# A change to a kernel

A Trainium2 kernel in raw Bass. Each change is traced through the code before it is run; then its result is given, and at the end why.

## The inputs

The reference program's inputs, by name, type and shape:

~~~text
L0_attn_x: float32 [16, 512, 256]
L0_attn_W_in: float32 [512, 256]
L0_attn_W_state: float32 [128, 256]
L0_attn_W_dt: float32 [128, 256]
L0_attn_b_dt: float32 [128]
L0_attn_A_log: float32 [128]
L0_attn_W_C: float32 [256, 128]
L0_attn_D: float32 [256]
L0_attn_W_out: float32 [256, 256]
L0_ffn_W_r: float32 [256, 256]
L0_ffn_W_k: float32 [256, 256]
L0_ffn_W_v: float32 [256, 256]
L0_ffn_mu_r: float32 [256]
L0_ffn_mu_k: float32 [256]
L0_c: float32 [16, 256]
L0_wmod: float32 [256, 1536]
~~~

## The kernel

This version passes the check below. Parts that the changes do not touch are left out, as marked.

~~~python
from contextlib import ExitStack
import numpy as np
import concourse.bass as bass
from concourse import mybir
F32 = mybir.dt.float32
F32R = mybir.dt.float32r
BF16 = mybir.dt.bfloat16
ALU = mybir.AluOpType
ACT = mybir.ActivationFunctionType
P = 128
EPS = 1e-5
RATE_EPS = 1e-4
DT_MAX = 10.0
GATE_MIN = 0.25
def before(eng, sem, count):
    if count > 0:
        eng.wait_ge(sem, count)
def adaln_block(nc, x_tok_d, x_ch_d, w_d, wmod_d, c_d, cols_d, ident_d, out_d):
    NB, T, C = x_tok_d.shape
    CH = C // P
    TT = T // P
    NS = P
    EXP_MAX = float(np.expm1(DT_MAX))
    with ExitStack() as ctx:
        def sb(name, shape, dt=F32):
            return ctx.enter_context(nc.sbuf_tensor(name, shape, dt))
        def sem(name):
            return ctx.enter_context(nc.semaphore(name))
        def sems(name, n=CH):
            return [sem(f"{name}{i}") for i in range(n)]
        w_in = sb("w_in", [P, w_d.shape[1]])
        w_early = w_in[:, 0:CH * 3 * C].rearrange("p (c n) -> p c n", c=CH)
        w_late = w_in[:, CH * 3 * C:CH * 7 * C].rearrange("p (c n) -> p c n", c=CH)
        w_y = w_in[:, CH * 7 * C:]
        IN_U, DT_STATE, GATE = 0, C, C + 2 * NS
        MIX_K, MIX_R, MIX_V, OUT = 0, C, 2 * C, 3 * C
# ... lines 37 to 40 left out
        wl_hi = sb("wl_hi", [P, CH, 4 * C], F32R)
        wy_hi = sb("wy_hi", [P, C], F32R)
        wy_lo = sb("wy_lo", [P, C], F32R)
        wl_lo = sb("wl_lo", [P, CH, 4 * C], F32R)
        ident = sb("ident", [P, P])
# ... lines 46 to 55 left out
        half_neg = sb("half_neg", [P, TT])
# ... lines 57 to 59 left out
        KEY, REC = 0, 1
        x_tok = sb("x_tok", [P, 3, TT, C])
        x_ch = sb("x_ch", [P, 2, CH, T])
        x1 = sb("x1", [P, 3, CH, T])
        stats1 = sb("stats1", [P, 2, TT, 6])
        mv1 = sb("mv1", [P, 2, TT, 2])
        spread1 = sb("spread1", [P, 2, 2, TT])
        rstd1 = sb("rstd1", [P, 2, TT])
        shift1 = sb("shift1", [P, 2, TT])
        xn1 = sb("xn1", [P, TT, C])
        stats2 = sb("stats2", [P, 2, TT, 6])
# ... lines 71 to 76 stand in the diff
        dt = sb("dt", [P, T])
        decay = sb("decay", [P, T])
        state = sb("state", [P, T])
        state_hi = sb("state_hi", [P, T], F32R)
        state_lo = sb("state_lo", [P, T], F32R)
        silu = sb("silu", [P, CH, T])
        z = sb("z", [P, CH, T])
# ... lines 84 to 86 left out
        xk = sb("xk", [P, CH, T])
        xk_hi = sb("xk_hi", [P, CH, T], F32R)
        xk_lo = sb("xk_lo", [P, CH, T], F32R)
        xr = sb("xr", [P, CH, T])
        xr_hi = sb("xr_hi", [P, CH, T], F32R)
        xr_lo = sb("xr_lo", [P, CH, T], F32R)
        k_act = sb("k_act", [P, CH, T])
        k_hi = sb("k_hi", [P, CH, T], F32R)
        k_lo = sb("k_lo", [P, CH, T], F32R)
        r_gate = sb("r_gate", [P, CH, T])
        x2 = wmod[:].rearrange("p a b -> p (a b)")[:, 0:2 * CH * T].rearrange("p (q c t) -> p q c t", q=2, c=CH)
        WHOLE, LAST = 2, NB - 1
        slot = [ctx.enter_context(nc.psum_tensor(f"slot{i}", [P, CH, T], F32)) for i in range(4)]
        ps_front, ps_y = slot[0], slot[0]
        ps_o, ps_r = slot[1], slot[1]
        ps_v = slot[3]
        ps_n = slot[2]
        def ps_h(k):
            return slot[1] if 0 < k <= WHOLE else slot[0]
# ... lines 106 to 112 stand in the diff
        s_wmod, s_wmod2, s_cols, s_c, s_id = sem("wmod_first_in"), sem("wmod_rest_in"), sem("cols_in"), sem("c_in"), sem("ident_in")
        s_xt = sems("x_tok_in", 3)
        s_xc = sems("x_ch_in", 2)
        s_out = sems("x2_out", 2)
        zeros_ok, consts_ok, csilu_ok, front_ps, front_ok = sem("zeros_ok"), sem("consts_ok"), sem("csilu_ok"), sem("front_ps"), sem("front_ok")
        mod1_ps, mod1_ok, mod_ps, mod_ok, mod_step = sem("mod1_ps"), sem("mod1_ok"), sem("mod_ps"), sem("mod_ok"), sem("mod_step")
        rate_step, rate_exp, rate_ln, rate_ok = sem("rate_step"), sem("rate_exp"), sem("rate_ln"), sem("rate_ok")
        wsplit_hi, wsplit_lo = sem("wsplit_hi"), sem("wsplit_lo")
# ... lines 121 to 133 stand in the diff
        hlo_ok, zlo_ok, xklo_ok, xrlo_ok, klo_ok = sems("hlo_ok"), sems("zlo_ok"), sems("xklo_ok"), sems("xrlo_ok"), sems("klo_ok")
        def col(j):
            return cols[:, j:j + 1]
        def mod_at(j, k):
            return mod[:, j, k:k + 1]
        def live(k):
            return 0 <= k < NB
        STEPS = range(3, NB + 4)
        def split(k):
            return WHOLE <= k < LAST
        block = ctx.enter_context(nc.Block())
        @block.sync
        def _(sp):
# ... lines 147 to 163 left out
            for s in range(0, NB + 4):
# ... lines 165 to 169 left out
                if live(d):
                    if d < NB - 1:
                        sp.wait_ge(x2_ok[1], d + 1)
                        sp.wait_ge(x2_ok[0], d + 1)
                        sp.dma_start(out_d[d].rearrange("(c p) t -> p c t", p=P), x2[:, d % 2]).then_inc(s_out[d % 2], 16)
                    else:
                        for c in (0, 1):
                            sp.wait_ge(x2_ok[c], d + 1)
# ... lines 178 to 185 left out
        def _(pe):
            def half(outs, w, at, x, c, first=False, last=False):
                for d, out in enumerate(outs):
                    ins = nc.tensor.matmul(out, w[:, c, at + d * P:at + (d + 1) * P], x[:, c, :], start=first, stop=last)
                return ins
            def to_channels(out, x, tiles=range(TT)):
                for c in range(CH):
                    for t in tiles:
                        last = nc.tensor.transpose(out[:, c, t * P:(t + 1) * P], x[:, t, c * P:(c + 1) * P], ident[:])
                return last
            def modulation(first, n, out):
                for j in range(n):
                    for c in range(CH):
                        last = nc.tensor.matmul(out[:, j * NB:(j + 1) * NB], wmod[:, c, (first + j) * P:(first + j + 1) * P],
# ... lines 200 to 206 left out
            r_out, v_out = [ps_r[:, d, :] for d in range(CH)], [ps_v[:, d, :] for d in range(CH)]
            def first_norm(k):
                pe.wait_ge(xn1a_ok, k + 1)
                pe.wait_ge(xn1b_ok, k + 1)
                if 0 < k <= WHOLE:
                    before(pe, x1_ok[0], k - 1)
                    before(pe, x1_ok[1], k - 1)
                else:
                    before(pe, z_ok[0], k)
                    before(pe, z_ok[1], k)
# ... lines 217 to 222 left out
            def attention_out(k, i):
                pe.wait_ge(h_ok, k + 2)
                pe.wait_ge(z_ok[i], k + 1)
                last = half(o_out, w_late, OUT, z, i, first=(i == 0), last=(i == CH - 1))
                if i == CH - 1:
                    last.then_inc(o_ps, 1)
            def front_high(k):
                for i in range(CH):
                    half(dt_out, wf_hi, 0, h_hi, i, first=(i == 0))
                    half(dt_out, wf_lo, 0, h_hi, i)
                for i in range(CH):
                    half(b_out, wf_hi, NS, h_hi, i, first=(i == 0))
                    half(b_out, wf_lo, NS, h_hi, i)
            def gate_high(k):
                g_out = [ps_gate(k)[:, d, :] for d in range(CH)]
                for i in range(CH):
                    half(g_out, wf_hi, 2 * NS, h_hi, i, first=(i == 0))
# ... lines 240 to 246 left out
            def front_low(k):
                pe.wait_ge(hlo_ok[0], k)
                pe.wait_ge(hlo_ok[1], k)
                half(dt_out, wf_hi, 0, h_lo, 0)
                half(dt_out, wf_hi, 0, h_lo, 1, last=True).then_inc(dt_ps, 1)
                half(b_out, wf_hi, NS, h_lo, 0)
                half(b_out, wf_hi, NS, h_lo, 1, last=True).then_inc(b_ps, 1)
# ... lines 254 to 261 stand in the diff
                    for i in range(CH):
                        last = nc.tensor.transpose(ps_x1(k)[:, t, i * P:(i + 1) * P], x1[:, k % 3, i, t * P:(t + 1) * P], ident[:])
                last.then_inc(t2_ps, 1)
            pe.wait_ge(zeros_ok, 1)
            keep_warm(slot[0][:, 0, :], 10)
            pe.wait_ge(s_w, 16)
            for m in range(CH):
                for c in range(CH):
                    last = nc.tensor.matmul(slot[1][:, m, 0:2 * NS], w_early[:, c, IN_U + m * P:IN_U + (m + 1) * P], w_early[:, c, DT_STATE:DT_STATE + 2 * NS],
# ... lines 271 to 274 left out
            modulation(0, 4, slot[2][:, 0, :]).then_inc(mod1_ps, 1)
            pe.wait_ge(s_id, 16)
            first_norm(0)
            keep_warm(slot[3][:, 0, :], 4)
            pe.wait_ge(front_ok, 1)
            pe.wait_ge(h0_ok, 1)
            half(dt_out, w_front, 0, h[:, 0], 0, first=True)
            pe.wait_ge(h_ok, 1)
            half(dt_out, w_front, 0, h[:, 0], 1, last=True).then_inc(dt_ps, 1)
            half(b_out, w_front, NS, h[:, 0], 0, first=True)
# ... lines 285 to 287 left out
            half(g_out, w_early, GATE, h[:, 0], 0, first=True)
            half(g_out, w_early, GATE, h[:, 0], 1, last=True).then_inc(g_ps, 1)
            pe.wait_ge(s_wmod2, 16)
            modulation(4, 3, slot[2][:, 1, :])
# ... lines 292 to 294 left out
            modulation(7, 5, slot[2][:, 1, 3 * NB:]).then_inc(mod_ps, 1)
# ... lines 296 to 299 left out
            pe.wait_ge(z_ok[1], 1)
# ... lines 301 to 306 left out
            token_stats(0)
# ... lines 308 to 311 left out
            pe.wait_ge(z_ok[0], 2)
            pe.wait_ge(z_ok[1], 2)
            front_high(2)
            pe.wait_ge(xn2a_ok, 1)
            pe.wait_ge(xn2b_ok, 1)
            to_channels(ps_n, xn2).then_inc(t3_ps, 1)
            front_low(2)
            gate_low(2)
            attention_out(1, 0)
# ... lines 321 to 342 stand in the diff
                if live(b) and b > WHOLE:
                    pe.wait_ge(hhi_ok, b)
# ... lines 345 to 358 stand in the diff
                    pe.wait_ge(hlo_ok[0], b)
# ... lines 360 to 366 stand in the diff
                    if not live(c):
                        pe.wait_ge(tanh_ok, d)
                    half(r_out, wl_hi, MIX_R, xr_hi, 0, first=True)
                    half(r_out, wl_lo, MIX_R, xr_hi, 0)
                if live(b) and b > WHOLE:
                    half(b_out, wf_hi, NS, h_lo, 0)
                    half(b_out, wf_hi, NS, h_lo, 1, last=True).then_inc(b_ps, 1)
                if live(b) and b > WHOLE:
                    before(pe, relu_ok, b - 1)
                    gate_high(b)
                if live(d):
                    pe.wait_ge(xrhi_ok[1], d + 1)
                    half(r_out, wl_hi, MIX_R, xr_hi, 1)
                    half(r_out, wl_lo, MIX_R, xr_hi, 1)
                if live(b) and b > WHOLE:
                    gate_low(b)
                if live(d):
                    pe.wait_ge(xrlo_ok[0], d + 1)
                    half(r_out, wl_hi, MIX_R, xr_lo, 0)
# ... lines 386 to 390 left out
                        for i in range(CH):
                            nc.tensor.matmul(ps_y[:, i, :], wy_hi[:, i * P:(i + 1) * P], state_hi[:], start=True, stop=False)
                            nc.tensor.matmul(ps_y[:, i, :], wy_lo[:, i * P:(i + 1) * P], state_hi[:], start=False, stop=False)
                    else:
                        state_out(b)
                if split(b):
                    pe.wait_ge(slo_ok, b - WHOLE + 1)
# ... lines 398 to 404 stand in the diff
                        if b == WHOLE:
                            pe.wait_ge(relu_ok, d + 1)
                    else:
                        pe.wait_ge(relu_ok, d + 1)
                    to_channels(ps_n, xn2, range(0, TT // 2))
# ... lines 410 to 436 stand in the diff
                    before(pe, tanh_ok, d + 1 if live(d) else 0)
                    if split(b):
                        if b == WHOLE:
                            pe.wait_ge(wl_lo_ok, 4)
                        pe.wait_ge(zhi_ok[0], b - WHOLE + 1)
                        half(o_out, wl_hi, OUT, z_hi, 0, first=True)
                        half(o_out, wl_lo, OUT, z_hi, 0)
                    else:
                        pe.wait_ge(z_ok[0], b + 1)
                        half(o_out, w_late, OUT, z, 0, first=True)
                if live(d) and d < LAST:
                    pe.wait_ge(klo_ok[1], d + 1)
                    half(v_out, wl_hi, MIX_V, k_lo, 1, last=True).then_inc(v_ps, 1)
                if split(b):
                    pe.wait_ge(zhi_ok[1], b - WHOLE + 1)
                    half(o_out, wl_hi, OUT, z_hi, 1)
                    half(o_out, wl_lo, OUT, z_hi, 1)
                elif live(b):
                    pe.wait_ge(z_ok[1], b + 1)
                    half(o_out, w_late, OUT, z, 1, last=True).then_inc(o_ps, 1)
        @block.scalar
        def _(act):
            act.dma_start(c_sb[:], c_d).then_inc(s_c, 16)
            act.dma_start(cols[:], cols_d).then_inc(s_cols, 16)
            act.dma_start(ident[:], ident_d).then_inc(s_id, 16)
# ... lines 462 to 465 left out
            nc.scalar.activation(rate[:, 1:2], rate[:, 0:1], ACT.Exp, scale=-1.0).then_inc(rate_exp, 1)
            act.wait_ge(rate_exp, 1)
            nc.scalar.activation(rate[:, 2:3], rate[:, 1:2], ACT.Ln, bias=1.0).then_inc(rate_ln, 1)
            def gate(k):
                act.wait_ge(r_ps, k + 1)
                before(act, rv_ok, k)
                nc.scalar.activation(r_gate[:], ps_r[:], ACT.Tanh, scale=0.5).then_inc(tanh_ok, 1)
            def ln1_apply(k):
                act.wait_ge(shift1_ok, k + 1)
                before(act, t1_ps, k)
                for t in range(TT // 2):
                    last = nc.scalar.activation(xn1[:, t, :], x_tok[:, k % 3, t, :], ACT.Identity,
                                                bias=shift1[:, k % 2, t:t + 1], scale=rstd1[:, k % 2, t:t + 1])
                last.then_inc(xn1a_ok, 1)
            def previous(mix, i, k):
                return nc.scalar.activation(prev[:, mix, i, 1:T + 1], ps_n[:, i, :], ACT.Identity,
                                            bias=mod_at(SHIFT2 + i, k), scale=mix_prev[:, mix, i, k:k + 1])
            def modulated(k, i):
                return nc.scalar.activation(h[:, k % 2, i, :], ps_h(k)[:, i, :], ACT.Identity, bias=mod_at(SHIFT1 + i, k), scale=mod_at(SCALE1 + i, k))
            def rounded_h(k):
                act.wait_ge(h_ok, k + 1)
                before(act, g_ps, k if k > 1 else 0)
                nc.scalar.copy(h_hi[:], h[:, k % 2]).then_inc(hhi_ok, 1)
            def exponential(k):
                act.wait_ge(dt_ps, k + 1)
                nc.scalar.activation(dt[:], ps_front[:, 0, :], ACT.Exp, bias=col(B_DT)).then_inc(e_ok, 1)
            def decays(k):
                act.wait_ge(clip_ok, k + 1)
                nc.scalar.activation(dt[:], dt[:], ACT.Ln, bias=1.0).then_inc(l_ok, 1)
                act.wait_ge(l_ok, k + 1)
                before(act, state_ok, k)
                if k == 0:
                    act.wait_ge(rate_ok, 1)
                nc.scalar.activation(decay[:], dt[:], ACT.Exp, scale=rate[:, 0:1]).then_inc(decay_ok, 1)
            def rounded_xk(k, i):
                act.wait_ge(xk_ok[i], k + 1)
                if i == 0:
                    before(act, k_ps, k)
                nc.scalar.copy(xk_hi[:, i], xk[:, i]).then_inc(xkhi_ok[i], 1)
            def gate_silu(k):
                act.wait_ge(g_ps, k + 1)
                before(act, yg_ok, k)
# ... lines 508 to 519 left out
            for at in (MIX_K, MIX_R):
                nc.scalar.copy(wl_hi[:, :, at:at + C], w_late[:, :, at:at + C]).then_inc(wl_hi_ok, 1)
# ... lines 522 to 530 left out
            for at in (MIX_V, OUT):
                nc.scalar.copy(wl_hi[:, :, at:at + C], w_late[:, :, at:at + C]).then_inc(wl_hi_ok, 1)
# ... lines 533 to 542 left out
            act.wait_ge(t3_ps, 1)
            previous(KEY, 0, 0)
            previous(REC, 0, 0).then_inc(prev_ok[0], 1)
            exponential(2)
            previous(REC, 1, 0)
            previous(KEY, 1, 0).then_inc(prev_ok[1], 1)
            rounded_xk(0, 0)
            decays(2)
            rounded_xk(0, 1)
            nc.scalar.preload_act_table_set("silu_and_others")
            gate_silu(2)
            for s in STEPS:
                a, b, c, d = s, s - 1, s - 2, s - 3
# ... lines 556 to 569 stand in the diff
                    rounded_h(b)
                if live(d):
                    act.wait_ge(xr_ok[0], d + 1)
                    before(act, r_ps, d)
                    nc.scalar.copy(xr_hi[:, 0], xr[:, 0]).then_inc(xrhi_ok[0], 1)
                if live(b) and b > WHOLE:
                    nc.scalar.preload_act_table_set("natural_log_exp_and_others")
                if live(d):
                    act.wait_ge(xr_ok[1], d + 1)
                    nc.scalar.copy(xr_hi[:, 1], xr[:, 1]).then_inc(xrhi_ok[1], 1)
# ... lines 580 to 586 stand in the diff
                    nc.scalar.activation(k_act[:], ps_k(d)[:], ACT.Relu).then_inc(relu_ok, 1)
                if live(b):
                    if b > WHOLE:
                        decays(b)
                        nc.scalar.preload_act_table_set("silu_and_others")
                if live(a) and a > WHOLE + 1:
                    ln1_apply(a)
                if split(b):
                    act.wait_ge(state_ok, b + 1)
# ... lines 596 to 612 stand in the diff
                    before(act, xr_ok[0], c)
                    previous(REC, 0, c).then_inc(prev_ok[0], 1)
                if split(b):
# ... lines 616 to 627 stand in the diff
            def chained(sem_, ins, steps=[0]):
                steps[0] += 1
                ins.then_inc(sem_, 1)
                dve.wait_ge(sem_, steps[0])
            def statistics(x, st, st_ok):
                for t in range(TT):
                    last = nc.vector.bn_stats(st[:, t, :], x[:, t, :])
                last.then_inc(st_ok, 1)
            def mean_variance(st, mv, st_ok, halves_ok, spread_ok, mv_ok, k):
                dve.wait_ge(st_ok, k + 1)
                nc.vector.tensor_tensor(mv[:, 2, :], st[:, :, 1], st[:, :, 4], ALU.subtract)
# ... lines 639 to 644 stand in the diff
            def ln1_stats(k):
                dve.wait_ge(s_xt[k % 3], 16 * (k // 3 + 1))
                statistics(x_tok[:, k % 3], stats1[:, k % 2], st1_ok)
            def ln1_mean_variance(k):
                before(dve, shift1_ok, k - 1)
                dve.wait_ge(st1_ok, k + 1)
                for t in range(TT):
                    last = nc.vector.bn_aggr(mv1[:, k % 2, t, :], stats1[:, k % 2, t, :])
                last.then_inc(mv1_ok, 1)
            def ln1_apply(k):
                dve.wait_ge(shift1_ok, k + 1)
                before(dve, t1_ps, k)
                for t in range(TT // 2, TT):
                    last = nc.vector.tensor_scalar(xn1[:, t, :], x_tok[:, k % 3, t, :], rstd1[:, k % 2, t:t + 1], shift1[:, k % 2, t:t + 1], ALU.mult, ALU.add)
                last.then_inc(xn1b_ok, 1)
            def ln2_apply(k, tiles, done):
                for t in tiles:
                    last = nc.vector.tensor_scalar(xn2[:, t, :], ps_x1(k)[:, t, :], mv2[:, k % 2, 0, t:t + 1], rstd2[:, k % 2, t:t + 1], ALU.subtract, ALU.mult)
                last.then_inc(done, 1)
            def rest_of_modulation():
                dve.wait_ge(mod_ps, 1)
                chained(mod_step, nc.vector.tensor_copy(mod[:, 4:12, :], slot[2][:, 1, 0:8 * NB].rearrange("p (j b) -> p j b", b=NB)))
                nc.vector.tensor_scalar(gate_sgn[:], mod[:, 4:12, :], 0.0, 2.0, ALU.is_ge, ALU.mult)
                chained(mod_step, nc.vector.scalar_tensor_tensor(gate_abs[:], mod[:, 4:12, :], -1.0, mod[:, 4:12, :], ALU.mult, ALU.max))
                nc.vector.tensor_scalar(mod[:, SCALE2:SCALE2 + CH, :], mod[:, SCALE2:SCALE2 + CH, :], 1.0, None, ALU.add)
                nc.vector.tensor_scalar(gate_abs[:, 0:CH], gate_abs[:, 0:CH], GATE_MIN, None, ALU.max)
                chained(mod_step, nc.vector.tensor_scalar(gate_abs[:, 6:6 + CH], gate_abs[:, 6:6 + CH], GATE_MIN, 0.5, ALU.max, ALU.mult))
                nc.vector.scalar_tensor_tensor(mod[:, GATE1:GATE1 + CH, :], gate_sgn[:, 0:CH], -1.0, gate_abs[:, 0:CH], ALU.add, ALU.mult)
                nc.vector.scalar_tensor_tensor(mod[:, GATE2:GATE2 + CH, :], gate_sgn[:, 6:6 + CH], -1.0, gate_abs[:, 6:6 + CH], ALU.add, ALU.mult).then_inc(mod_ok, 1)
                for mix, mu in ((KEY, MU_K), (REC, MU_R)):
                    for i in range(CH):
                        last = nc.vector.tensor_scalar(mix_new[:, mix, :, i, :], mod[:, SHIFT2 + i:SHIFT2 + i + 3:2, :], col(mu + i), None, ALU.mult)
                chained(mod_step, last)
                for mix in (KEY, REC):
                    last = nc.vector.tensor_tensor(mix_prev[:, mix], mod[:, SCALE2:SCALE2 + CH, :], mix_now[:, mix], ALU.subtract)
                last.then_inc(mix_ok, 1)
            def residual(k, i):
                nc.vector.scalar_tensor_tensor(x2[:, k % 2, i], ps_v[:, i], mod_at(GATE2 + i, k), x1[:, k % 3, i, :], ALU.mult, ALU.add).then_inc(x2_ok[i], 1)
            def after_attention(k):
                dve.wait_ge(o_ps, k + 1)
                dve.wait_ge(s_xc[k % 2], 16 * (k // 2 + 1))
                for i in (1, 0):
                    before(dve, x2_ok[i], k - 2)
                    nc.vector.scalar_tensor_tensor(x1[:, k % 3, i, :], ps_o[:, i, :], mod_at(GATE1 + i, k), x_ch[:, k % 2, i, :], ALU.mult, ALU.add).then_inc(x1_ok[i], 1)
            def mixed(x, mix, i, k, done):
                nc.vector.scalar_tensor_tensor(x[:, i, :], ps_n[:, i, :], mix_now[:, mix, i, k:k + 1], prev[:, mix, i, 0:T], ALU.mult, ALU.add).then_inc(done, 1)
# ... lines 691 to 693 left out
            def driven(k):
                dve.wait_ge(decay_ok, k + 1)
                dve.wait_ge(b_ps, k + 1)
                nc.vector.scalar_tensor_tensor(ps_front[:, 1, :], decay[:], 1.0, ps_front[:, 1, :], ALU.subtract, ALU.mult).then_inc(drive_ok, 1)
            def scanned(k):
# ... lines 699 to 701 left out
                else:
                    before(dve, y_ps, k)
                nc.vector.tensor_tensor_scan(state[:], decay[:], ps_front[:, 1, :], 0.0, ALU.mult, ALU.subtract).then_inc(state_ok, 1)
            def gated(k):
                dve.wait_ge(y_ps, k + 1)
                dve.wait_ge(silu_ok, k + 1)
                nc.vector.tensor_tensor(ps_y[:], silu[:], ps_y[:], ALU.mult).then_inc(yg_ok, 1)
                dve.wait_ge(yg_ok, k + 1)
                dve.wait_ge(h_ok, k + 1)
                for i in range(CH):
                    if split(k - 1):
                        dve.wait_ge(zlo_ok[i], k - WHOLE)
                    else:
                        before(dve, o_ps, k)
                    nc.vector.scalar_tensor_tensor(z[:, i, :], h[:, k % 2, i, :], col(D0 + i), ps_y[:, i, :], ALU.mult, ALU.add).then_inc(z_ok[i], 1)
            def after_transpose(k):
                dve.wait_ge(t2_ps, k + 1)
                statistics(ps_x1(k), stats2[:, k % 2], st2_ok)
                before(dve, rstd2_ok, k - 1)
                mean_variance(stats2[:, k % 2], mv2[:, k % 2], st2_ok, halves2_ok, spread2_ok, mv2_ok, k)
            def normalised(k):
# ... lines 723 to 736 stand in the diff
            dve.wait_ge(s_cols, 16)
            nc.vector.tensor_scalar(rate[:, 1:2], col(A_LOG), -1.0, None, ALU.mult).then_inc(rate_step, 1)
            dve.wait_ge(rate_step, 1)
            nc.vector.tensor_tensor(rate[:, 0:1], rate[:, 1:2], col(A_LOG), ALU.max).then_inc(rate_step, 1)
            ln1_apply(0)
            dve.wait_ge(front_ps, 1)
            nc.vector.tensor_copy(w_front[:], slot[1][:, :, 0:2 * NS]).then_inc(front_ok, 1)
            dve.wait_ge(mod1_ps, 1)
            chained(mod_step, nc.vector.tensor_copy(mod[:, 0:4, :], slot[2][:, 0, 0:4 * NB].rearrange("p (j b) -> p j b", b=NB)))
# ... lines 746 to 751 left out
            nc.vector.tensor_tensor(wf_lo[:, :, 0:2 * NS], w_front[:], wf_hi[:, :, 0:2 * NS].bitcast(F32), ALU.subtract).then_inc(wsplit_lo, 1)
            nc.vector.tensor_tensor(wf_lo[:, :, 2 * NS:], w_early[:, :, GATE:GATE + C], wf_hi[:, :, 2 * NS:].bitcast(F32), ALU.subtract).then_inc(wsplit_lo, 1)
# ... lines 754 to 758 left out
            nc.vector.tensor_scalar(rate[:, 0:1], rate[:, 0:1], -1.0, None, ALU.mult).then_inc(rate_ok, 1)
# ... lines 760 to 769 left out
            for i in range(CH):
                dve.wait_ge(hhi_ok, 1)
                nc.vector.tensor_tensor(h_lo[:, i], h[:, 1, i], h_hi[:, i].bitcast(F32), ALU.subtract).then_inc(hlo_ok[i], 1)
# ... lines 773 to 790 left out
            scanned(2)
            after_transpose(1)
            for s in STEPS:
                a, b, c, d = s, s - 1, s - 2, s - 3
                if live(b) and b > WHOLE:
                    scanned(b)
                if live(c):
# ... lines 798 to 812 stand in the diff
                    dve.wait_ge(s_out[d % 2], 16 * (d // 2))
                    for i, v_done in ((0, v_half_ps), (1, v_ps)):
                        dve.wait_ge(v_done, 1 if i == 0 else d + 1)
                        nc.vector.scalar_tensor_tensor(ps_v[:, i], r_gate[:, i], 1.0, ps_v[:, i], ALU.add, ALU.mult).then_inc(rv_ok, 1)
                        dve.wait_ge(rv_ok, d + 1 + i)
                        residual(d, i)
                elif live(d):
                    dve.wait_ge(v_ps, d + 1)
                    dve.wait_ge(tanh_ok, d + 1)
                    nc.vector.scalar_tensor_tensor(ps_v[:], r_gate[:], 1.0, ps_v[:], ALU.add, ALU.mult).then_inc(rv_ok, 1)
                if live(a + 2):
                    ln1_mean_variance(a + 2)
                if b == LAST:
                    after_attention(b)
                if live(d) and d < LAST:
                    dve.wait_ge(rv_ok, d + 1)
                    before(dve, s_out[d % 2], 16 * (d // 2))
                    for i in range(CH):
                        residual(d, i)
                if live(b) and b < LAST:
# ... lines 833 to 842 left out
        def _(pool):
            def low_part(lo, x, hi, there, used, done, k):
                pool.wait_ge(there, k + 1)
                before(pool, used, k)
                nc.gpsimd.tensor_tensor(lo, x, hi.bitcast(F32), ALU.subtract).then_inc(done, 1)
            def ln1_scale(k):
                pool.wait_ge(mv1_ok, k + 1)
                before(pool, xn1a_ok, k - 1)
                before(pool, xn1b_ok, k - 1)
                nc.gpsimd.tensor_scalar(spread1[:, k % 2, 0, :], mv1[:, k % 2, :, 0], -1.0, None, ALU.mult)
# ... lines 853 to 856 left out
                nc.gpsimd.tensor_tensor(shift1[:, k % 2], spread1[:, k % 2, 0, :], rstd1[:, k % 2], ALU.mult).then_inc(shift1_ok, 1)
            def weight_low_part(n, at):
                pool.wait_ge(wl_hi_ok, n)
                nc.gpsimd.tensor_tensor(wl_lo[:, :, at:at + C], w_late[:, :, at:at + C], wl_hi[:, :, at:at + C].bitcast(F32), ALU.subtract).then_inc(wl_lo_ok, 1)
            nc.gpsimd.memset(zeros[:], 0.0).then_inc(zeros_ok, 1)
            pool.wait_ge(consts_ok, 1)
            def second_scale(k):
                pool.wait_ge(mv2_ok, k + 1)
# ... lines 865 to 870 stand in the diff
                    before(pool, x_done, k)
                nc.gpsimd.tensor_copy(prev[:, :, :, 0], mix_first[:, :, :, k]).then_inc(first_ok, 1)
            def low_state(k):
                pool.wait_ge(shi_ok, k - WHOLE + 1)
                pool.wait_ge(y_ps, k)
                nc.gpsimd.tensor_tensor(state_lo[:], state[:], state_hi[:].bitcast(F32), ALU.subtract).then_inc(slo_ok, 1)
            def low_h(k):
                for i in range(CH):
                    pool.wait_ge(hhi_ok, k)
                    pool.wait_ge(g_ps, k)
                    nc.gpsimd.tensor_tensor(h_lo[:, i], h[:, k % 2, i], h_hi[:, i].bitcast(F32), ALU.subtract).then_inc(hlo_ok[i], 1)
            ln1_scale(0)
            ln1_scale(1)
            weight_low_part(1, MIX_K)
            ln1_scale(2)
            weight_low_part(2, MIX_R)
            weight_low_part(3, MIX_V)
            second_scale(0)
            ln1_scale(3)
            low_h(2)
            weight_low_part(4, OUT)
            pool.wait_ge(wy_hi_ok, 1)
# ... lines 893 to 899 stand in the diff
                    low_h(b)
                if live(d):
# ... lines 902 to 910 stand in the diff
                if live(a + 1):
                    ln1_scale(a + 1)
                if live(d) and d < LAST:
                    for i in range(CH):
                        low_part(k_lo[:, i], k_act[:, i], k_hi[:, i], kact_ok, v_ps, klo_ok[i], d)
                if split(b):
                    for i in range(CH):
                        pool.wait_ge(zhi_ok[i], b - WHOLE + 1)
                        pool.wait_ge(o_ps, b)
                        nc.gpsimd.tensor_tensor(z_lo[:, i], z[:, i], z_hi[:, i].bitcast(F32), ALU.subtract).then_inc(zlo_ok[i], 1)
def kernel(**inputs):
# ... lines 922 to 924 left out
    C = a["x"].shape[2]
# ... lines 926 to 928 left out
    arrays = {
# ... lines 930 to 940 left out
        "ident": np.eye(P, dtype=np.float32),
# ... lines 942 to 949 left out
~~~

## The check

Each version is built for the chip and then run in the instruction-level simulator with its race detector on. The run must end, and the outputs must be finite and agree with the reference within bounds. A version can fail by a data race, a semaphore race, a deadlock, NaN or inf, wrong values, a read of memory that it has not written, or a refusal by the build. The simulator fills memory that was never written with NaN and refuses most reads of bytes that still belong to an earlier tile. The race detector takes semaphore waits and drains, with what follows from them, as order. Queue order serves between TensorE's matmuls and transposes, except in the row-tile case below; on another engine it does not order a compute instruction's write after an earlier compute instruction's read, whatever the distance. It also counts as data races, when nothing orders them, two engines on one PSUM bank and 32-partition quadrant, reads included; two matmuls from different row tiles of one tiling mode into one bank and quadrant; and two Pool instructions in which different Q7 cores both read or both write the same 16 partitions, the cores being counted from each operand's start partition. A wait on an engine's compute instruction covers its earlier compute instructions. Most reads of SBUF or PSUM bytes last written under another tensor's name are refused, padding included.

## Change 1, to the kernel above

~~~diff
--- before.py
+++ after.py
@@ -71,6 +71,8 @@
         mv2 = sb("mv2", [P, 2, 5, TT])
         rstd2 = sb("rstd2", [P, 2, TT])
         xn2 = sb("xn2", [P, TT, C])
+        shift2 = sb("shift2", [P, TT])
+        neg_mean2 = sb("neg_mean2", [P, TT])
         h = sb("h", [P, 2, CH, T])
         h_hi = sb("h_hi", [P, CH, T], F32R)
         h_lo = sb("h_lo", [P, CH, T], F32R)
@@ -106,7 +108,7 @@
         def ps_gate(k):
             return slot[3] if k <= WHOLE else slot[2]
         def ps_x1(k):
-            return (slot[2] if k == 0 else slot[3])[:].rearrange("p a b -> p (a b)").rearrange("p (t c) -> p t c", t=TT)
+            return (slot[2] if k == 0 else slot[3] if k < LAST else slot[0])[:].rearrange("p a b -> p (a b)").rearrange("p (t c) -> p t c", t=TT)
         def ps_k(k):
             return slot[2] if k < LAST else slot[0]
         s_w, s_wgate, s_wl, s_wy = sem("w_in"), sem("w_gate_in"), sem("w_late_in"), sem("w_y_in")
@@ -121,13 +123,16 @@
         wl_hi_ok, wl_lo_ok, wy_hi_ok, wy_lo_ok = sem("wl_hi_ok"), sem("wl_lo_ok"), sem("wy_hi_ok"), sem("wy_lo_ok")
         mix_step, mix_ok = sem("mix_step"), sem("mix_ok")
         t1_ps, dt_ps, b_ps, g_ps, y_ps, o_ps = sem("t1_ps"), sem("dt_ps"), sem("b_ps"), sem("g_ps"), sem("y_ps"), sem("o_ps")
-        t2_ps, t3_ps, k_ps, r_ps, v_half_ps, v_ps = sem("t2_ps"), sem("t3_ps"), sem("k_ps"), sem("r_ps"), sem("v_half_ps"), sem("v_ps")
+        t2_ps, t3_half_ps, t3_ps, k_half_ps, k_ps, r_ps, v_half_ps, v_ps = sem("t2_ps"), sem("t3_half_ps"), sem("t3_ps"), sem("k_half_ps"), sem("k_ps"), sem("r_ps"), sem("v_half_ps"), sem("v_ps")
         xn1a_ok, h0_ok, h_ok, hhi_ok, e_ok, l_ok, decay_ok = sem("xn1a_ok"), sem("h0_ok"), sem("h_ok"), sem("hhi_ok"), sem("e_ok"), sem("l_ok"), sem("decay_ok")
         shi_ok, silu_ok, tanh_ok, khi_ok, relu_ok, kact_ok = sem("shi_ok"), sem("silu_ok"), sem("tanh_ok"), sem("khi_ok"), sem("relu_ok"), sem("kact_ok")
         zhi_ok, prev_ok, xkhi_ok, xrhi_ok = sems("zhi_ok"), sems("prev_ok"), sems("xkhi_ok"), sems("xrhi_ok")
         st1_ok, mv1_ok, xn1b_ok = sem("st1_ok"), sem("mv1_ok"), sem("xn1b_ok")
         st2_ok, halves2_ok, spread2_ok, mv2_ok = sem("st2_ok"), sem("halves2_ok"), sem("spread2_ok"), sem("mv2_ok")
         xn2a_ok, xn2b_ok = sem("xn2a_ok"), sem("xn2b_ok")
+        shift2_ok, half_k_ok = sem("shift2_ok"), sems("half_k_ok")
+        half_relu_ok = sems("half_relu_ok")
+        khi_half_ok = sems("khi_half_ok")
         clip_ok, drive_ok, state_ok, yg_ok, rv_ok = sem("clip_ok"), sem("drive_ok"), sem("state_ok"), sem("yg_ok"), sem("rv_ok")
         z_ok, x1_ok, xk_ok, xr_ok, x2_ok = sems("z_ok"), sems("x1_ok"), sems("xk_ok"), sems("xr_ok"), sems("x2_ok")
         spread1_ok, slo_ok, rstd1_ok, shift1_ok, rstd2_ok, first_ok = sem("spread1_ok"), sem("slo_ok"), sem("rstd1_ok"), sem("shift1_ok"), sem("rstd2_ok"), sem("first_ok")
@@ -254,8 +259,12 @@
             def token_stats(k):
                 pe.wait_ge(x1_ok[0], k + 1)
                 pe.wait_ge(x1_ok[1], k + 1)
-                before(pe, x2_ok[0], k - 1)
-                before(pe, x2_ok[1], k - 1)
+                if k < LAST:
+                    before(pe, x2_ok[0], k - 1)
+                    before(pe, x2_ok[1], k - 1)
+                else:
+                    pe.wait_ge(z_ok[0], k + 1)
+                    pe.wait_ge(z_ok[1], k + 1)
                 if k == 1:
                     pe.wait_ge(silu_ok, WHOLE + 1)
                 for t in range(TT):
@@ -321,22 +330,33 @@
             attention_out(1, 1)
             for s in STEPS:
                 a, b, c, d = s, s - 1, s - 2, s - 3
-                if live(d):
+                if d == LAST:
+                    k_out = [ps_k(d)[:, i, :] for i in range(CH)]
+                    pe.wait_ge(xn2a_ok, d + 1)
+                    pe.wait_ge(xn2b_ok, d + 1)
+                    for j in range(CH):
+                        for i in range(CH):
+                            pe.wait_ge(xk_ok[i], d + 1)
+                            last = half([k_out[j]], w_late, MIX_K + j * P, xk, i, first=(i == 0), last=(i == CH - 1))
+                        last.then_inc(k_half_ps if j == 0 else k_ps, 1)
+                elif live(d):
                     if d == 0:
                         pe.wait_ge(wl_lo_ok, 3)
                     pe.wait_ge(xkhi_ok[0], d + 1)
                     k_out = [ps_k(d)[:, i, :] for i in range(CH)]
-                    for done in (*xk_ok, *xr_ok) if d < LAST else z_ok:
+                    for done in (*xk_ok, *xr_ok):
                         pe.wait_ge(done, d + 1)
                     half(k_out, wl_hi, MIX_K, xk_hi, 0, first=True)
                     half(k_out, wl_lo, MIX_K, xk_hi, 0)
                 if split(c):
                     pe.wait_ge(zlo_ok[0], c - WHOLE + 1)
                     half(o_out, wl_hi, OUT, z_lo, 0)
-                if live(d):
+                if live(d) and d < LAST:
                     pe.wait_ge(xkhi_ok[1], d + 1)
                     half(k_out, wl_hi, MIX_K, xk_hi, 1)
                     half(k_out, wl_lo, MIX_K, xk_hi, 1)
+                if c == LAST:
+                    token_stats(c)
                 if split(c):
                     pe.wait_ge(zlo_ok[1], c - WHOLE + 1)
                     half(o_out, wl_hi, OUT, z_lo, 1, last=True).then_inc(o_ps, 1)
@@ -345,14 +365,14 @@
                     for i in range(CH):
                         half(dt_out, wf_hi, 0, h_hi, i, first=(i == 0))
                         half(dt_out, wf_lo, 0, h_hi, i)
-                if live(d):
+                if live(d) and d < LAST:
                     pe.wait_ge(xklo_ok[0], d + 1)
                     half(k_out, wl_hi, MIX_K, xk_lo, 0)
                 if live(b) and b > WHOLE:
                     for i in range(CH):
                         half(b_out, wf_hi, NS, h_hi, i, first=(i == 0))
                         half(b_out, wf_lo, NS, h_hi, i)
-                if live(d):
+                if live(d) and d < LAST:
                     pe.wait_ge(xklo_ok[1], d + 1)
                     half(k_out, wl_hi, MIX_K, xk_lo, 1, last=True).then_inc(k_ps, 1)
                 if live(b) and b > WHOLE:
@@ -360,7 +380,7 @@
                     pe.wait_ge(hlo_ok[1], b)
                     half(dt_out, wf_hi, 0, h_lo, 0)
                     half(dt_out, wf_hi, 0, h_lo, 1, last=True).then_inc(dt_ps, 1)
-                if live(c):
+                if live(c) and c < LAST:
                     token_stats(c)
                 if live(d):
                     pe.wait_ge(xrhi_ok[0], d + 1)
@@ -398,7 +418,7 @@
                     for i in range(CH):
                         last = nc.tensor.matmul(ps_y[:, i, :], wy_hi[:, i * P:(i + 1) * P], state_lo[:], start=False, stop=True)
                     last.then_inc(y_ps, 1)
-                if live(c):
+                if live(c) and c < LAST:
                     pe.wait_ge(xn2a_ok, c + 1)
                     if live(b):
                         pe.wait_ge(silu_ok, b + 1)
@@ -410,27 +430,37 @@
                 if live(d):
                     pe.wait_ge(xrlo_ok[1], d + 1)
                     half(r_out, wl_hi, MIX_R, xr_lo, 1, last=True).then_inc(r_ps, 1)
-                if live(c):
+                if live(c) and c < LAST:
                     pe.wait_ge(xn2b_ok, c + 1)
                     to_channels(ps_n, xn2, range(TT // 2, TT)).then_inc(t3_ps, 1)
-                if live(d):
+                if d == LAST:
+                    pe.wait_ge(x2_ok[0], d)
+                    pe.wait_ge(x2_ok[1], d)
+                    for j in range(CH):
+                        for i in range(CH):
+                            pe.wait_ge(khi_half_ok[i], 1)
+                            half([v_out[j]], wl_hi, MIX_V + j * P, k_hi, i, first=(i == 0))
+                            half([v_out[j]], wl_lo, MIX_V + j * P, k_hi, i)
+                        for i in range(CH):
+                            pe.wait_ge(klo_ok[i], d + 1)
+                            last = half([v_out[j]], wl_hi, MIX_V + j * P, k_lo, i, last=(i == CH - 1))
+                        last.then_inc(v_half_ps if j == 0 else v_ps, 1)
+                elif live(d):
                     pe.wait_ge(khi_ok, d + 1)
-                    if not live(c):
-                        pe.wait_ge(x2_ok[0], d)
-                        pe.wait_ge(x2_ok[1], d)
-                    for j, outs in enumerate([v_out] if d < LAST else [[v] for v in v_out]):
-                        for i in range(CH):
-                            half(outs, wl_hi, MIX_V + j * P, k_hi, i, first=(i == 0))
-                            half(outs, wl_lo, MIX_V + j * P, k_hi, i)
+                    for i in range(CH):
+                        half(v_out, wl_hi, MIX_V, k_hi, i, first=(i == 0))
+                        half(v_out, wl_lo, MIX_V, k_hi, i)
+                        if c == LAST and i == 0:
+                            pe.wait_ge(relu_ok, d + 1)
+                            pe.wait_ge(xn2a_ok, c + 1)
+                            pe.wait_ge(xn2b_ok, c + 1)
+                            for j in range(CH):
+                                for t in range(TT):
+                                    last = nc.tensor.transpose(ps_n[:, j, t * P:(t + 1) * P], xn2[:, t, j * P:(j + 1) * P], ident[:])
+                                last.then_inc(t3_half_ps if j == 0 else t3_ps, 1)
                 if live(a):
                     first_norm(a)
-                if d == LAST:
-                    pe.wait_ge(klo_ok[0], d + 1)
-                    pe.wait_ge(klo_ok[1], d + 1)
-                    for j in range(CH):
-                        half([v_out[j]], wl_hi, MIX_V + j * P, k_lo, 0)
-                        half([v_out[j]], wl_hi, MIX_V + j * P, k_lo, 1, last=True).then_inc(v_half_ps if j == 0 else v_ps, 1)
-                elif live(d):
+                if live(d) and d < LAST:
                     pe.wait_ge(klo_ok[0], d + 1)
                     half(v_out, wl_hi, MIX_V, k_lo, 0)
                 if live(b):
@@ -556,14 +586,14 @@
                 if split(c):
                     act.wait_ge(z_ok[1], c + 1)
                     nc.scalar.copy(z_hi[:, 1], z[:, 1]).then_inc(zhi_ok[1], 1)
-                if live(d) and d > 0:
+                if 0 < d < LAST:
                     rounded_xk(d, 0)
                 if live(b) and b > WHOLE:
                     act.wait_ge(t1_ps, b + 1)
                     act.wait_ge(z_ok[0], b - 1)
                     act.wait_ge(z_ok[1], b - 1)
                     modulated(b, 0)
-                if live(d) and d > 0:
+                if 0 < d < LAST:
                     rounded_xk(d, 1)
                 if live(b) and b > WHOLE:
                     modulated(b, 1).then_inc(h_ok, 1)
@@ -580,7 +610,7 @@
                 if live(b):
                     if b > WHOLE:
                         exponential(b)
-                if live(d):
+                if live(d) and d < LAST:
                     act.wait_ge(k_ps, d + 1)
                     before(act, klo_ok[0], d)
                     before(act, klo_ok[1], d)
@@ -596,17 +626,35 @@
                     act.wait_ge(y_ps, b)
                     nc.scalar.copy(state_hi[:], state[:]).then_inc(shi_ok, 1)
                 if live(d):
-                    act.wait_ge(relu_ok, d + 1)
+                    if d < LAST:
+                        act.wait_ge(relu_ok, d + 1)
+                    else:
+                        act.wait_ge(klo_ok[0], d)
+                        act.wait_ge(klo_ok[1], d)
                     before(act, v_ps, d)
-                    nc.scalar.activation(k_hi[:], k_act[:], ACT.Square).then_inc(khi_ok, 1)
+                    if d < LAST:
+                        nc.scalar.activation(k_hi[:], k_act[:], ACT.Square).then_inc(khi_ok, 1)
+                    else:
+                        for i in range(CH):
+                            act.wait_ge(k_half_ps if i == 0 else k_ps, 1 if i == 0 else d + 1)
+                            nc.scalar.activation(k_act[:, i], ps_k(d)[:, i], ACT.Relu).then_inc(half_relu_ok[i], 1)
+                            act.wait_ge(half_relu_ok[i], 1)
+                            nc.scalar.activation(k_hi[:, i], k_act[:, i], ACT.Square).then_inc(khi_half_ok[i], 1)
+                            nc.scalar.activation(k_act[:, i], k_act[:, i], ACT.Square).then_inc(half_k_ok[i], 1)
                 if live(b):
                     if b > WHOLE:
                         gate_silu(b)
-                if live(d):
+                if c == LAST:
+                    act.wait_ge(shift2_ok, 1)
+                    act.wait_ge(t3_ps, c)
+                    for t in range(TT // 2, TT):
+                        last = nc.scalar.activation(xn2[:, t, :], ps_x1(c)[:, t, :], ACT.Identity, bias=shift2[:, t:t + 1], scale=rstd2[:, c % 2, t:t + 1])
+                    last.then_inc(xn2b_ok, 1)
+                if live(d) and d < LAST:
                     nc.scalar.activation(k_act[:], k_act[:], ACT.Square).then_inc(kact_ok, 1)
                 if live(d) and c < LAST or d == LAST:
                     gate(d)
-                if live(c):
+                if live(c) and c < LAST:
                     act.wait_ge(t3_ps, c + 1)
                     before(act, xk_ok[0], c)
                     previous(KEY, 0, c)
@@ -616,12 +664,24 @@
                     act.wait_ge(z_ok[0], b + 1)
                     before(act, o_ps, b)
                     nc.scalar.copy(z_hi[:, 0], z[:, 0]).then_inc(zhi_ok[0], 1)
-                if live(c):
+                if live(c) and c < LAST:
                     before(act, xr_ok[1], c)
                     previous(REC, 1, c)
                     before(act, xk_ok[1], c)
                     previous(KEY, 1, c).then_inc(prev_ok[1], 1)
                 if c == LAST:
+                    act.wait_ge(t3_half_ps, 1)
+                    act.wait_ge(xk_ok[0], c)
+                    previous(KEY, 0, c).then_inc(prev_ok[0], 1)
+                    act.wait_ge(t3_ps, c + 1)
+                    act.wait_ge(xk_ok[1], c)
+                    previous(KEY, 1, c).then_inc(prev_ok[1], 1)
+                    act.wait_ge(xr_ok[0], c)
+                    act.wait_ge(xk_ok[0], c + 1)
+                    previous(REC, 0, c).then_inc(prev_ok[0], 1)
+                    act.wait_ge(xr_ok[1], c)
+                    act.wait_ge(xk_ok[1], c + 1)
+                    previous(REC, 1, c).then_inc(prev_ok[1], 1)
                     gate(d)
         @block.vector
         def _(dve):
@@ -639,6 +699,8 @@
                 nc.vector.scalar_tensor_tensor(mv[:, 3, :], st[:, :, 2], EPS * C, st[:, :, 5], ALU.add, ALU.add).then_inc(halves_ok, 1)
                 dve.wait_ge(halves_ok, k + 1)
                 nc.vector.scalar_tensor_tensor(mv[:, 0, :], mv[:, 2, :], -0.5, st[:, :, 1], ALU.mult, ALU.add)
+                if k == LAST:
+                    nc.vector.scalar_tensor_tensor(neg_mean2[:], mv[:, 2, :], 0.5, st[:, :, 1], ALU.mult, ALU.subtract)
                 nc.vector.scalar_tensor_tensor(mv[:, 4, :], mv[:, 2, :], 0.25, mv[:, 2, :], ALU.mult, ALU.mult).then_inc(spread_ok, 1)
                 dve.wait_ge(spread_ok, k + 1)
                 nc.vector.scalar_tensor_tensor(mv[:, 1, :], mv[:, 3, :], 1.0 / C, mv[:, 4, :], ALU.mult, ALU.add).then_inc(mv_ok, 1)
@@ -723,14 +785,22 @@
                 dve.wait_ge(rstd2_ok, k + 1)
                 before(dve, t3_ps, k)
                 ln2_apply(k, range(0, TT // 2), xn2a_ok)
-                ln2_apply(k, range(TT // 2, TT), xn2b_ok)
+                if k < LAST:
+                    ln2_apply(k, range(TT // 2, TT), xn2b_ok)
             def mixing(k, i):
                 if i == 0:
                     dve.wait_ge(first_ok, k + 1)
                 dve.wait_ge(prev_ok[i], k + 1)
-                for x, mix, done, low in ((xk, KEY, xk_ok, xklo_ok), (xr, REC, xr_ok, xrlo_ok))[::1 if i == 0 or k == LAST else -1]:
+                for x, mix, done, low in ((xk, KEY, xk_ok, xklo_ok), (xr, REC, xr_ok, xrlo_ok))[::1 if i == 0 else -1]:
                     before(dve, low[i], k)
                     mixed(x, mix, i, k, done[i])
+            def mixing_last(k):
+                dve.wait_ge(first_ok, k + 1)
+                for n, (x, mix, done, low) in enumerate(((xk, KEY, xk_ok, xklo_ok), (xr, REC, xr_ok, xrlo_ok))):
+                    for i in range(CH):
+                        dve.wait_ge(prev_ok[i], k + 1 + n)
+                        dve.wait_ge(low[i], k)
+                        mixed(x, mix, i, k, done[i])
             nc.vector.memset(half_neg[:], -0.5).then_inc(consts_ok, 1)
             ln1_stats(0)
             ln1_mean_variance(0)
@@ -798,15 +868,17 @@
                     normalised(c)
                 if live(b):
                     gated(b)
-                if live(c):
+                if live(c) and c < LAST:
                     mixing(c, 0)
                     mixing(c, 1)
+                if c == LAST:
+                    mixing_last(c)
                 if live(a + 2):
                     ln1_stats(a + 2)
                 if d == LAST:
                     for i in range(CH):
-                        dve.wait_ge(kact_ok, d + 1)
-                        dve.wait_ge(khi_ok, d + 1)
+                        dve.wait_ge(half_k_ok[i], 1)
+                        dve.wait_ge(khi_half_ok[i], 1)
                         dve.wait_ge(v_ps, d)
                         nc.vector.tensor_tensor(k_lo[:, i], k_act[:, i], k_hi[:, i].bitcast(F32), ALU.subtract).then_inc(klo_ok[i], 1)
                     dve.wait_ge(tanh_ok, d + 1)
@@ -865,6 +937,9 @@
                 before(pool, xn2a_ok, k - 1)
                 before(pool, xn2b_ok, k - 1)
                 nc.gpsimd.tensor_tensor(rstd2[:, k % 2], mv2[:, k % 2, 1, :], half_neg[:], ALU.pow).then_inc(rstd2_ok, 1)
+                if k == LAST:
+                    pool.wait_ge(rstd2_ok, k + 1)
+                    nc.gpsimd.tensor_tensor(shift2[:], neg_mean2[:], rstd2[:, k % 2], ALU.mult).then_inc(shift2_ok, 1)
                 if k == 0:
                     pool.wait_ge(mix_ok, 1)
                 for x_done in (*xk_ok, *xr_ok):
@@ -893,7 +968,7 @@
             nc.gpsimd.tensor_tensor(wy_lo[:], w_y, wy_hi[:].bitcast(F32), ALU.subtract).then_inc(wy_lo_ok, 1)
             for s in STEPS:
                 a, b, c, d = s, s - 1, s - 2, s - 3
-                if live(d):
+                if live(d) and d < LAST:
                     for i in range(CH):
                         low_part(xk_lo[:, i], xk[:, i], xk_hi[:, i], xkhi_ok[i], k_ps, xklo_ok[i], d)
                 if live(b) and b > WHOLE:
@@ -902,9 +977,11 @@
                     low_part(xr_lo[:, 0], xr[:, 0], xr_hi[:, 0], xrhi_ok[0], r_ps, xrlo_ok[0], d)
                 if b == WHOLE:
                     low_state(b)
+                if c == LAST:
+                    low_part(xr_lo[:, 1], xr[:, 1], xr_hi[:, 1], xrhi_ok[1], r_ps, xrlo_ok[1], d)
                 if live(c):
                     second_scale(c)
-                if live(d):
+                if live(d) and c != LAST:
                     low_part(xr_lo[:, 1], xr[:, 1], xr_hi[:, 1], xrhi_ok[1], r_ps, xrlo_ok[1], d)
                 if split(b) and b > WHOLE:
                     low_state(b)
~~~

### Trace

1. Hunks in order.
- `shift2` and `neg_mean2`, [P, TT], are added.
- `ps_x1(LAST)` moves from slot[3] to slot[0].
- New semaphores: `t3_half_ps`, `k_half_ps`, `shift2_ok`, `half_k_ok`, `half_relu_ok`, `khi_half_ok`.
- `token_stats(LAST)` loses its `x2_ok` waits and gains `z_ok` waits.
- PE: K of the last image becomes plain fp32 in two halves. `token_stats(LAST)` is issued earlier. The transposes of `xn2` for LAST go inside V of LAST-1. V of LAST is grouped by output half.
- ACT: `rounded_xk` is dropped for LAST, relu and square go by half, half of `xn2` for LAST is made here, and the order of `previous` changes.
- DVE: `neg_mean2`, a half `ln2_apply`, `mixing_last`, and `k_lo` waits per half.
- Pool: `shift2` is made, `xk_lo` for LAST is dropped, and `xr_lo[:, 1]` of LAST-1 moves before `second_scale(LAST)`.

2. Two new tiles of TT floats are small growth. `neg_mean2` = 0.5·(m0−m1) − m0 = −(m0+m1)/2, the negated mean. DVE writes it before `spread_ok`, and `mv_ok` follows. Pool waits `mv2_ok` before `second_scale`, and the `shift2` product additionally waits `rstd2_ok, k + 1`. ACT waits `shift2_ok, 1` before it reads `shift2` and `rstd2`. These operands are SBUF on Pool, so they are legal.

3. Slot[0] for `ps_x1(LAST)`: its earlier user is `ps_y(LAST)`, last read by `gated(LAST)`, which increments `z_ok[i]`. The added `pe.wait_ge(z_ok[0], k + 1)` and its twin order the transposes after those reads. The scan of `ps_front` precedes them on DVE and is covered too. `x1` of LAST is covered by `x1_ok >= LAST+1`.

4. What did the removed waits protect? The old call had `before(pe, x2_ok[i], k - 1)`, at k = LAST meaning `x2_ok >= LAST-1`, that is `residual(LAST-2)` done. That instruction reads `ps_v`, slot[3]. The transposes no longer touch slot[3], but V(LAST-1) still does, in the same step s = LAST+2 (c = LAST, d = LAST-1): `half(v_out, wl_hi, MIX_V, k_hi, i, first=(i == 0))`. Does another wait order that overwrite after `residual(LAST-2)`?

5. DVE order in step s = LAST+1 (b = LAST, d = LAST-2): `scanned(b)`, `normalised(c)`, `gated(b)`, `mixing`, then the in-place product with `rv_ok`, then `if b == LAST: after_attention(b)`, then `residual(d, i)` for i = 0, 1. With NB = 4 for example: LAST = 3, `after_attention(3)` gives `x1_ok` = 4, and only afterwards `residual(1, 0)` and `residual(1, 1)` read slot[3], giving `x2_ok` = 2. So `x1_ok >= LAST+1` covers the product but not the residual. `z_ok >= LAST+1` is earlier still. The residual also waits `s_out` when `16 * (d // 2)` is positive, so on larger NB it may be held up by an output DMA.

6. PE waits in step s = LAST+2 up to the first V matmul, each traced to its DVE source:
- `xkhi_ok`, `xk_ok`, `xr_ok` >= LAST: `mixing(LAST-1)`, before the residual in DVE order.
- `x1_ok`, `z_ok` >= LAST+1: step 5.
- `xklo_ok[0]`, `xklo_ok[1]`: Pool, after `xkhi_ok` and `k_ps`; Pool's earlier work (`second_scale(LAST-1)`, `k_lo` of LAST-2) leads only to `mv2_ok >= LAST`, to other DVE signals from before the residual, and to PE and ACT signals.
- `xrhi_ok[0]`, `xrhi_ok[1]`: ACT after `xr_ok >= LAST`, again `mixing(LAST-1)`.
- `xrlo_ok[0]`, `xrlo_ok[1]` >= LAST: Pool.
- `khi_ok >= LAST`: ACT after `relu_ok` and `v_ps >= LAST-1`; relu waits `k_ps` and `klo_ok`.

7. Could Pool's `xrlo_ok[1]` bring the order? Formerly `low_part(xr_lo[:, 1]...)` stood after `second_scale(LAST)`, which waits `mv2_ok >= LAST+1`, DVE work depending on `t2_ps >= LAST+1` and issued after the residual. Now `if c == LAST: low_part(xr_lo[:, 1], ...)` stands before `second_scale(c)`, so that chain is gone as well.

8. Could ACT bring it? ACT's `shift2_ok` wait comes after `khi_ok`. `gate(LAST-1)`, with its `rv_ok` wait, is at the end of that step. In step LAST+1, `gate(LAST-2)` waits only `rv_ok >= LAST-2`, the previous image. Nothing there reaches the residual.

9. `pe.wait_ge(xn2a_ok, c + 1)` does cover it, since `normalised(LAST)` is later on DVE. It stands after the first `wl_hi` and `wl_lo` matmuls of i = 0, which already write both halves of slot[3]. The `x2_ok >= d` waits sit only under `d == LAST`. The first V matmuls of LAST-1 therefore race with reads of slot[3] by `residual(LAST-2)`. It is a write after read across engines on the same bytes and banks. The left-out PE lines 386 to 390 lead into the `ps_y` work, which belongs to b, and b = LAST+1 is not live here.

10. Deadlock check. PE in V waits for `xn2a_ok` and `xn2b_ok`. DVE needs `rstd2_ok`; Pool needs `xrhi_ok[1]`, `r_ps` of LAST-2 and `mv2_ok`, all signalled from earlier work. ACT needs `shift2_ok` and `t3_ps >= LAST`. `relu_ok` follows `k_ps`, issued earlier. No cycle is seen.

11. `mixing_last`: ACT gives `prev_ok[0]` = LAST+1 after KEY 0, then REC 0 after `xk_ok[0] >= LAST+1` makes LAST+2. DVE waits `k + 1 + n`, the same counts. KEY 0 reads bank 0 of slot[2] after `t3_half_ps` while PE fills bank 1. With T = 512, DVE and ACT alternate per bank through `prev_ok` and `xk_ok`.

12. For `xn2`, `ps_x1(LAST)` is read by DVE in t = 0..TT/2−1 and by ACT in the rest. With C = 256 and TT = 4 these are separate banks. K of LAST into slot[0] waits `xn2a_ok` and `xn2b_ok >= LAST+1`, which closes that reuse. The last relu and square are chained by `half_relu_ok`, and `k_lo` waits `half_k_ok` and `khi_half_ok`.

13. Weighing: widths, counts and the new slot[0] accesses close. One hazard stays open: moving `ps_x1(LAST)` took the `x2_ok` wait away from V(LAST-1), and the Pool reorder removed the indirect path. Although timing usually puts the residual earlier, a detector that counts only waits and drains, with what follows from them, should report PE against DVE on slot[3]. The forecast is a data race.

Verdict before the run: it fails with a data race (chance of passing: 10 in 100).

### Result

The version failed with a data race.

~~~text
PsumBankConflict: PSUM bank conflict (core 0): PE WRITE(slot3) and the earlier DVE READ(slot3) both use PSUM bank 6, partitions 0-31, and nothing orders them: the earlier instruction is DVE instruction #613 and engine PE is only synchronized with DVE instructions through #612.
Prior Instruction I-4609 : DVE TensorScalarPtr wait:S[x2_out1]>=96 out=[dt.float32@wmod_set+1024:[[3072, 128], [1, 512]]] in=[dt.float32@slot3_set:[[1024, 128], [1, 512]], dt.float32@mod_set+173:[[192, 128], [1, 1]], dt.float32@x1_set+1024:[[3072, 128], [1, 512]]] op0=AluOpType.mult reverse0=False op1=AluOpType.add reverse1=False apply_transpose=False is_tensor_scalar_addr=False is_scalar_tensor_tensor=True is_tensor_tensor_scan=False negate_second_output=False  update:S[x2_ok0]++1
Current Instruction I-2365 :  PE Matmult wait:S[khi_ok]>=15 out=[dt.float32@slot3_set:[[1024, 128], [1, 512]]] in=[dt.float32r@k_hi_set:[[1024, 128], [1, 512]], dt.float32r@wl_hi_set+512:[[2048, 128], [1, 128]]] start_tensor_calc=True stop_tensor_calc=False tile_size=(128, 128) tile_position=(0, 0) 
~~~

## Trying a fix

Step 9 found this fault. With NB = 16, `khi_ok` >= 15 marks V(14) on PE; the DVE reader #613, with `x2_out1` >= 96 and update of `x2_ok0`, is `residual(13, 0)`. The repair returns both `x2_ok` >= 14 waits, placed before V's first write.

~~~diff
--- before.py
+++ after.py
@@ -447,4 +447,7 @@
                         last.then_inc(v_half_ps if j == 0 else v_ps, 1)
                 elif live(d):
+                    if c == LAST:
+                        pe.wait_ge(x2_ok[0], d)
+                        pe.wait_ge(x2_ok[1], d)
                     pe.wait_ge(khi_ok, d + 1)
                     for i in range(CH):
~~~

The waits cover both halves of `residual(13)` before either half of slot[3] is overwritten. That residual needs only V(13), `after_attention(15)` and an earlier output DMA, so no cycle is seen. The next increments, from `residual(14)`, follow V(14) and hence the waits. No space is added. A second fault in the new bank sharing or the `mixing_last` counts could still be hidden, though those recount as closed. Chance of passing: 87 in 100.

The patched version passed the check.

The pass confirms that the `x2_ok` waits order `residual(13)` before V(14); the patched version was not run on a chip. It cures the fault and gives up only the freedom of V(14) to start before that residual. The residual does not need "only V(13), `after_attention(15)` and an earlier output DMA": its product also stands behind `dve.wait_ge(tanh_ok, d + 1)`.

## Why change 1 failed

The rule comes from the check's text: two engines on one PSUM bank and quadrant must be ordered, and only waits and drains, with what follows from them, give that order.

Three paths gave it before the change. One was `before(pe, x2_ok[0], k - 1)` and its twin in `token_stats(15)`. One was `mv2_ok` through Pool's `second_scale(15)`, which preceded `xr_lo[:, 1]` of image 14. The third was PE's waits on `xn2a_ok` and `xn2b_ok`, which stood before V of image 14.

The PSUM page of the Trainium skill calls an actual overlap a `PSUM_COLLISION`, with wrong reads. A chip could therefore be harmed if the residual runs late, for instance held by its output DMA wait (not run).

The trace in hindsight. The forecast was right, and by the real cause. Steps 4 and 5 found the lost order, steps 6 to 8 excluded other paths, and step 9 named the pair. Step 13 names the Pool reorder as the one indirect path that was lost. The `xn2a_ok` and `xn2b_ok` waits, which used to stand before V, were another, and step 9 notes only where they stand now. Step 7's chain holds in the printed order: `after_attention(15)` precedes `residual(13, i)`, and the statistics of image 15 need `t2_ps` at 16. Step 9 mentions left-out PE lines, and the message confirms that they give no order. The patched version keeps the accesses of steps 3, 11 and 12 unchanged, so those doubts are settled for the check. It also keeps the changed order of V and ran to its end, so the cycle doubt of step 10 is settled for that order with the two waits added.

To carry over. When a tile's PSUM slot changes and its old waits are dropped, check whether a later matmul on the same queue, still writing the old slot, relied on them. Check it again when another engine's work is reordered around a semaphore that the matmul waits on, or when the matmul itself moves ahead of a wait.
